# A change to a kernel

A Trainium2 kernel in Tile. Each change is traced through the code before it is run; then its result is given, and at the end why.

## The inputs

From the reference program:

~~~python
kernel_name = 'mk_cond_seq_d1_seqx_r2_a9e13e'
_drawn_inputs = setup_inputs
def setup_inputs(seed: int=0):
    np.random.seed(seed)
    _w = jnp.asarray
    def _rec_inputs():
        import jax
        import jax.numpy as jnp
        _rk = jax.random.key(seed)
        x = 7.22e-05 + 1 * jax.random.normal(jax.random.fold_in(_rk, 1), (2, 2048, 512), jnp.float32)
        _lenS = 2048 - jax.random.randint(jax.random.fold_in(_rk, 7), (2,), 0, max(1, 2048 // 4) + 1, jnp.int32)
        _lenS2 = 2048 - jax.random.randint(jax.random.fold_in(_rk, 8), (2,), 0, max(1, 2048 // 4) + 1, jnp.int32)
        cond_1024 = 0.0061147 + 1.02565 * jax.random.normal(jax.random.fold_in(_rk, 11), (2, 512), jnp.float32)
        return (x, cond_1024)
    x, cond_1024 = _rec_inputs()
    def _L0_cond_setup():
        import jax, jax.numpy as jnp
        import numpy as np
        DIM = 512
        FF_MULT = 2
        EPS = 1e-06
        def _ln(x):
            mu = jnp.mean(x, axis=-1, keepdims=True)
            var = jnp.mean(jnp.square(x - mu), axis=-1, keepdims=True)
            return (x - mu) * jax.lax.rsqrt(var + EPS)
        key = jax.random.key(seed)
        ks = jax.random.split(key, 12)
        b, n, d = (4, 1024, DIM)
        h = FF_MULT * d
        s = lambda fan_in: 1.0 / np.sqrt(fan_in)
        return {'x': jax.random.normal(ks[0], (b, n, d), jnp.float32), 't': jax.random.normal(ks[1], (b, d), jnp.float32), 'ada_w': jax.random.normal(ks[2], (d, 6 * d), jnp.float32) * s(d), 'ada_b': jnp.zeros((6 * d,), jnp.float32), 'ssm_w1': jax.random.normal(ks[3], (d, d), jnp.float32) * s(d), 'ssm_b1': jnp.zeros((d,), jnp.float32), 'ssm_w2': jax.random.normal(ks[4], (d, d), jnp.float32) * s(d), 'ssm_b2': jnp.zeros((d,), jnp.float32), 'ff_w1': jax.random.normal(ks[5], (d, h), jnp.float32) * s(d), 'ff_b1': jnp.zeros((h,), jnp.float32), 'ff_w2': jax.random.normal(ks[6], (h, d), jnp.float32) * s(h), 'ff_b2': jnp.zeros((d,), jnp.float32)}
    _L0_cond_all = _L0_cond_setup()
    _L0_cond_in = {k: v for k, v in _L0_cond_all.items() if k in ('ada_w', 'ada_b', 'ssm_w1', 'ssm_b1', 'ssm_w2', 'ssm_b2', 'ff_w1', 'ff_b1', 'ff_w2', 'ff_b2')}
    del _L0_cond_all
    return {'x': x, 'cond_1024': cond_1024, 'L0_cond_ada_w': _L0_cond_in['ada_w'], 'L0_cond_ada_b': _L0_cond_in['ada_b'], 'L0_cond_ssm_w1': _L0_cond_in['ssm_w1'], 'L0_cond_ssm_b1': _L0_cond_in['ssm_b1'], 'L0_cond_ssm_w2': _L0_cond_in['ssm_w2'], 'L0_cond_ssm_b2': _L0_cond_in['ssm_b2'], 'L0_cond_ff_w1': _L0_cond_in['ff_w1'], 'L0_cond_ff_b1': _L0_cond_in['ff_b1'], 'L0_cond_ff_w2': _L0_cond_in['ff_w2'], 'L0_cond_ff_b2': _L0_cond_in['ff_b2']}
def setup_inputs(seed=0):
    import zlib
    import numpy as np
    out = dict(_drawn_inputs(seed))
    spreads = {'L0_cond_ada_b': (0.0, 0.1),
     'L0_cond_ssm_b1': (0.0, 0.1),
     'L0_cond_ssm_b2': (0.0, 0.1),
     'L0_cond_ff_b1': (0.0, 0.1),
     'L0_cond_ff_b2': (0.0, 0.1)}
    factors = {}
    for name, (base, spread) in spreads.items():
        noise = np.random.default_rng([zlib.crc32(name.encode()), seed]).standard_normal(out[name].shape)
        drawn = base * np.exp(spread * noise) if base else spread * noise
        out[name] = jnp.asarray(drawn.astype(out[name].dtype))
    for name, factor in factors.items():
        out[name] = (out[name] * factor).astype(out[name].dtype)
    return out
~~~

## The kernel

This version passes the check below.

~~~python
from contextlib import ExitStack
import concourse.bass as bass
import concourse.tile as tile
from concourse import bass_isa, mybir
from concourse._compat import with_exitstack
from concourse.masks import make_identity
F32 = mybir.dt.float32
F32R = mybir.dt.float32r
AF = mybir.ActivationFunctionType
ALU = mybir.AluOpType
EPS = 1e-06
class InOrder:
    def __init__(self, tc, engine):
        self.tc, self.engine = tc, engine
    def __getattr__(self, name):
        make = getattr(self.engine, name)
        def issue(*args, **kwargs):
            ins = make(*args, **kwargs)
            if hasattr(ins, "ins"):
                self.tc.keep_in_program_order(ins)
            return ins
        return issue
def run(*jobs):
    jobs = list(jobs)
    while jobs:
        jobs = [job for job in jobs if next(job, job) is not job]
@with_exitstack
def kernel_body(
    ctx: ExitStack,
    tc: tile.TileContext,
    x: bass.AP,
    cond: bass.AP,
    ada_w: bass.AP,
    ada_b: bass.AP,
    w1: bass.AP,
    b1: bass.AP,
    w2: bass.AP,
    b2: bass.AP,
    fw1: bass.AP,
    fb1: bass.AP,
    fw2: bass.AP,
    fb2: bass.AP,
    out: bass.AP,
):
    nc = tc.nc
    pe, act, dve, pool, sp = (
        InOrder(tc, e) for e in (nc.tensor, nc.scalar, nc.vector, nc.gpsimd, nc.sync)
    )
    P = 128
    B, N, D = x.shape
    H = fw1.shape[1]
    KD = D // P
    KH = H // P
    C = 4
    TB = C * P
    NBLK = B * N // TB
    PER_B = N // TB
    NADA = ada_w.shape[1] // D
    const = ctx.enter_context(tc.tile_pool(name="const", bufs=1))
    dram = ctx.enter_context(tc.tile_pool(name="dram", bufs=1, space=bass.MemoryType.DRAM))
    gp = ctx.enter_context(tc.tile_pool(name="gate", bufs=1))
    big = ctx.enter_context(tc.tile_pool(name="big", bufs=5))
    work = ctx.enter_context(tc.tile_pool(name="work", bufs=1))
    small = ctx.enter_context(tc.tile_pool(name="small", bufs=2))
    stage_ctx = ctx.enter_context(ExitStack())
    stage = stage_ctx.enter_context(tc.tile_pool(name="stage", bufs=4))
    ps_h = ctx.enter_context(tc.tile_pool(name="ps_h", bufs=4, space=bass.MemoryType.PSUM))
    ps_o = ctx.enter_context(tc.tile_pool(name="ps_o", bufs=4, space=bass.MemoryType.PSUM))
    x_blk = x.flatten_outer_dims().rearrange("(i p c) d -> i p c d", p=P, c=C)
    out_blk = out.flatten_outer_dims().rearrange("(i p c) d -> i p c d", p=P, c=C)
    def big_tile(name):
        return big.tile([P, C, D], F32, tag="big", name=name)
    def stage_tile(name):
        return stage.tile([P, C, D], F32, tag="stage", name=name)
    def half_tile(name):
        return work.tile([P, D], F32, tag="xn", name=name, bufs=XN)
    def res_tile(name):
        return work.tile([P, D], F32, tag="res", name=name, bufs=2)
    XN, NN, NH = 3, 6, 3
    WARM = (6, 6, 16, 3)
    ident = const.tile([P, P], F32, tag="ident", name="ident")
    make_identity(nc, ident)
    mhalf = const.tile([P, C], F32, tag="mhalf", name="mhalf")
    pool.memset(mhalf, -0.5)
    one = const.tile([P, 1], F32, tag="one", name="one")
    pool.memset(one, 1.0)
    R_ADA = 0
    R_B1 = R_ADA + NADA * KD
    R_FB1 = R_B1 + KD
    ROWS = R_FB1 + KH
    crow = half_tile("crow")[: B * KD, :P]
    rows = half_tile("rows")[:R_B1, :P]
    brows = half_tile("brows")[: ROWS - R_B1, :P]
    sp.dma_start(out=crow, in_=cond.rearrange("b (k p) -> (b k) p", p=P))
    xs = {}
    def load_x(i, pieces=1):
        xs[i] = big_tile(f"x_{i}")
        n = C // pieces
        for c in range(0, C, n):
            sp.dma_start(out=xs[i][:, c : c + n, :], in_=x_blk[i][:, c : c + n, :])
    ada_k = ada_w.rearrange("(k p) n -> p k n", p=P)
    ada = {}
    def load_ada(g, t):
        ada[g] = t
        sp.dma_start(out=t, in_=ada_k[:, :, g * D : (g + 1) * D])
    def ada_tile(name):
        return work.tile([P, C, D], F32, tag="ada", name=name)
    def parts_of(name, w, where=const):
        shape = [P, w.shape[0] // P, w.shape[1]]
        return (
            where.tile(shape, F32R, tag=f"{name}_hi", name=f"{name}_hi"),
            where.tile(shape, F32R, tag=f"{name}_lo", name=f"{name}_lo"),
        )
    def split_w(t, both, r, n, engine=pool):
        hi, lo = (part[:, r, n] for part in both)
        act.activation(hi, t, AF.Copy)
        engine.tensor_tensor(lo, t, hi.bitcast(F32), ALU.subtract)
    def load_w(name, w, r, n, new, pieces=1):
        src = w.rearrange("(k p) n -> p k n", p=P)
        t = new(f"{name}_{r}_{n}")
        m = KD // pieces
        for k in range(0, KD, m):
            sp.dma_start(
                out=t[:, k : k + m, :], in_=src[:, r + k : r + k + m, n : n + D]
            )
        return [
            lambda k=k: split_w(t[:, k, :], parts[name], r + k, slice(n, n + D)) for k in range(KD)
        ]
    parts = {name: parts_of(name, w) for name, w in (("w1", w1), ("w2", w2), ("fw1", fw1))}
    first = [stage_tile("ada_a"), stage_tile("ada_b")]
    w1_t = stage_tile("w1_t")
    w1_k = w1.rearrange("(k p) n -> p k n", p=P)
    chunk = {}
    for kk in range(KD):
        chunk[kk] = first[kk // 2].rearrange("p c (h z) -> p (c h) z", z=P)
        chunk[kk] = chunk[kk][:, kk % 2 * 2 * KD : (kk % 2 + 1) * 2 * KD, :].rearrange(
            "p (g k) z -> p g k z", g=2
        )
        for g in range(2):
            n = g * D + kk * P
            sp.dma_start(out=chunk[kk][:, g], in_=ada_k[:, :, n : n + P])
        if kk == 0:
            sp.dma_start(out=rows, in_=ada_b.rearrange("(k p) -> k p", p=P))
            load_x(0, C)
        sp.dma_start(out=w1_t[:, kk, :], in_=w1_k[:, kk, :])
    sp.dma_start(out=brows[:KD, :], in_=b1.rearrange("(k p) -> k p", p=P))
    sp.dma_start(out=brows[KD:, :], in_=fb1.rearrange("(k p) -> k p", p=P))
    split_w2 = load_w("w2", w2, 0, 0, stage_tile, 2)
    load_x(1)
    load_ada(2, ada_tile("ada_2_0"))
    siluT = const.tile([P, KD, B], F32, tag="siluT", name="siluT")
    pt = ps_o.tile([P, 512], F32, tag="o", name="condT")
    pe.transpose(pt[:, : B * KD], crow, ident[: B * KD, : B * KD])
    act.activation(
        siluT.rearrange("p k b -> p b k"),
        pt[:, : B * KD].rearrange("p (b k) -> p b k", b=B),
        AF.Silu,
    )
    table = small.tile([P, 1], F32, tag="table", name="table", bufs=1)
    act.activation(table, one, AF.Gelu)
    warm = ps_h.tile([P, 512], F32, tag="h", name="warm")
    def warm_up(n):
        for _ in range(n):
            pe.matmul(warm[:, :P], ident, ident, start=True, stop=True)
    colsT = const.tile([P, ROWS], F32, tag="colsT", name="colsT")
    b1T = colsT[:, R_B1:R_FB1]
    fb1T = colsT[:, R_FB1:ROWS]
    adabT = colsT[:, R_ADA:R_B1].rearrange("p (g k) -> p g k", k=KD)
    def columns(t, r):
        pt = ps_o.tile([P, 512], F32, tag="o", name=f"rowsT_{r}")
        n = t.shape[0]
        pe.transpose(pt[:, :n], t, ident[:n, :n])
        act.copy(colsT[:, r : r + n], pt[:, :n])
    mods = {
        which: const.tile([P, 2, KD, B], F32, tag=f"mod{which}", name=f"mod{which}")
        for which in (1, 2)
    }
    gate, kept = {}, {}
    def partial(acc, src, b):
        for k in range(KD):
            if k == 0:
                dve.tensor_scalar(acc, src(k), siluT[:, k, b : b + 1], None, ALU.mult)
            else:
                dve.scalar_tensor_tensor(
                    acc, src(k), siluT[:, k, b : b + 1], acc, ALU.mult, ALU.add
                )
            yield
    def sums(name, acc, n, banks=ps_o, tag="o"):
        pm = banks.tile([P, 512], F32, tag=tag, name=f"pm_{name}")
        for j in range(n):
            pe.matmul(
                pm[:, j : j + 1], acc[:, j * P : (j + 1) * P], one, start=True, stop=True
            )
        return pm
    def first_modulation(kk):
        acc = res_tile(f"acc_{kk}")[:, : 2 * P]
        job = partial(
            acc.rearrange("p (g z) -> p g z", g=2), lambda k: chunk[kk][:, :, k, :], 0
        )
        def rest():
            pm = sums(f"mod1_{kk}", acc, 2)
            for g in range(2):
                act.activation(
                    mods[1][:, g, kk, 0:1],
                    pm[:, g : g + 1],
                    AF.Identity,
                    bias=adabT[:, g, kk : kk + 1],
                )
        return job, rest
    def ada_partial(g, b):
        acc = work.tile([P, D], F32, tag="acc", name=f"acc_{g}_{b}", bufs=1)
        return acc, partial(acc, lambda k: ada[g][:, k, :], b)
    def second_modulation(g):
        acc, job = ada_partial(g, 0)
        def rest():
            pm = sums(f"mod2_{g}", acc, KD, ps_h, "h")
            dve.tensor_tensor(mods[2][:, g - 3, :, 0], pm[:, :KD], adabT[:, g, :], ALU.add)
        return job, rest
    def add_all(out, acc):
        pool.partition_all_reduce(out, acc, P, bass_isa.ReduceOp.add)
    def new_gate(which, b):
        return gp.tile([P, 2, D], F32, tag=f"gate{which}", name=f"gate{which}_{b}")
    def make_gate(which, g, b, acc, t, n):
        add_all(t[:, 0, :], acc)
        row, row2 = half_tile(f"adab_{g}_{b}")[:n], half_tile(f"bias_{g}_{b}")[:n]
        sp.dma_start(
            out=row, in_=ada_b[g * D : (g + 1) * D].unsqueeze(0).to_broadcast([n, D])
        )
        sp.dma_start(out=row2, in_=(b2, fb2)[which - 1].unsqueeze(0).to_broadcast([n, D]))
        def rest():
            dve.tensor_tensor(t[:n, 0, :], t[:n, 0, :], row, ALU.add)
            dve.tensor_tensor(t[:n, 1, :], t[:n, 0, :], row2, ALU.mult)
        return rest
    def first_gate(which, g):
        gate[which] = new_gate(which, 0)
        acc, job = ada_partial(g, 0)
        return job, lambda: make_gate(which, g, 0, acc, gate[which], P)
    def later(b):
        for g in range(NADA):
            load_ada(g, ada_tile(f"ada_{g}_{b}"))
            yield
            acc, job = ada_partial(g, b)
            run(job)
            which = 1 + g // 3
            if g % 3 == 2:
                t = ada[g][:, :2, :]
                rest = make_gate(which, g, b, acc, t, 1)
                yield
                rest()
                kept[which, b] = dram.tile([1, 2, D], F32, tag=f"g{g}_{b}", name=f"g{g}_{b}")
                sp.dma_start(out=kept[which, b], in_=t[:1])
            else:
                row = half_tile(f"mrow_{g}_{b}")
                add_all(row, acc)
                yield
                row = row.rearrange("p (k z) -> p k z", z=P)
                diag = res_tile(f"diag_{g}_{b}").rearrange("p (k z) -> p k z", z=P)
                eye = ident.unsqueeze(1).to_broadcast([P, KD, P])
                dve.tensor_tensor(diag, row, eye, ALU.mult)
                col = small.tile([P, KD], F32, tag="mcol", name=f"mcol_{g}_{b}")
                dve.tensor_reduce(col, diag, mybir.AxisListType.X, ALU.add)
                dve.tensor_tensor(
                    mods[which][:, g % 3, :, b], col, adabT[:, g, :], ALU.add
                )
    def load_gate(which, b):
        gate[which] = new_gate(which, b)
        sp.dma_start(out=gate[which], in_=kept[which, b].to_broadcast([P, 2, D]))
    stat, raw, transit = {}, {}, {}
    def stats(i, which, pieces=1):
        xt = xs[i]
        st = small.tile([P, C, nc.vector.BN_STATS_DIM], F32, tag="st", name=f"st{which}_{i}")
        mv = small.tile([P, C, nc.vector.BN_AGGR_DIM], F32, tag="mv", name=f"mv{which}_{i}")
        ve = small.tile([P, C], F32, tag="ve", name=f"ve{which}_{i}")
        rstd = small.tile([P, C], F32, tag="rstd", name=f"rstd{which}_{i}")
        stat[i, which] = mv, rstd
        n = C // pieces
        for c in range(C + 1):
            if c < C:
                dve.bn_stats(st[:, c, :], xt[:, c, :])
                yield
            if c:
                dve.bn_aggr(mv[:, c - 1, :], st[:, c - 1, :])
                yield
                if c % n == 0:
                    s = slice(c - n, c)
                    dve.tensor_scalar(ve[:, s], mv[:, s, 1], EPS, None, ALU.add)
                    pool.tensor_tensor(rstd[:, s], ve[:, s], mhalf[:, s], ALU.pow)
                    yield
    def norm(i, which, c, t):
        mv, rstd = stat[i, which]
        dve.tensor_scalar(
            t, xs[i][:, c, :], mv[:, c, 0:1], rstd[:, c : c + 1], ALU.subtract, ALU.mult
        )
    def transposed(i, which):
        t = big_tile(f"T{which}_{i}").rearrange("p j z -> p (j z)")
        tv = t.rearrange("p (j c k t) -> p c k j t", j=4, c=C, k=KD)
        for c in range(C):
            xn = half_tile(f"xn{which}_{i}_{c}")
            norm(i, which, c, xn)
            dve.transpose(tv[:, c], xn.rearrange("p (k j t) -> p k j t", j=4, t=32))
            if c == C // 2 - 1:
                yield
        d = dram.tile([4, P, TB], F32, tag="T", name=f"D{which}_{i}", bufs=2)
        sp.dma_start(
            out=d.rearrange("j p z -> p j z"), in_=t.rearrange("p (j z) -> p j z", j=4)
        )
        transit[i, which] = d
    def arrived(i, which):
        d = transit.pop((i, which))
        r = big_tile(f"raw{which}_{i}")
        for j in range(4):
            sp.dma_start(
                out=r[32 * j : 32 * (j + 1)], in_=d[j].rearrange("(q f) z -> f q z", f=32)
            )
        r = r.rearrange("p q (c k t) -> p k c q t", c=C, k=KD)
        raw[i, which] = [r[:, k] for k in range(KD)]
    def add_bias(i, which):
        for c in range(C):
            pool.tensor_tensor(xs[i][:, c, :], xs[i][:, c, :], gate[which][:, 1, :], ALU.add)
    def split(name, tag, bufs, shape, make):
        f = work.tile([P, TB], F32, tag="f", name=f"f_{name}", bufs=2)
        hi = work.tile([P, TB], F32R, tag=f"{tag}hi", name=f"hi_{name}", bufs=bufs)
        lo = work.tile([P, TB], F32R, tag=f"{tag}lo", name=f"lo_{name}", bufs=bufs)
        make(shape(hi))
        make(shape(f))
        dve.tensor_tensor(lo, f, hi.bitcast(F32), ALU.subtract)
        return hi, lo
    ns = {}
    def modulated(i, which, k):
        b = i // PER_B
        src = raw[i, which][k]
        flat = len(src.shape) == 2
        shift, scale = (mods[which][:, s, k, b : b + 1] for s in range(2))
        ns[i, which, k] = split(
            f"n{which}_{i}_{k}",
            "n",
            NN,
            lambda o: o if flat else o.rearrange("p (c q t) -> p c q t", c=C, q=4),
            lambda o: act.activation(o, src, AF.Identity, bias=shift, scale=scale),
        )
    W = {1: ("w1", "w2", b1T, AF.Gelu), 2: ("fw1", "fw2", fb1T, AF.Gelu_apprx_tanh)}
    hs, phs, pos = {}, {}, {}
    def hidden(i, which, m, k, passes=(0, 1)):
        whi, wlo = parts[W[which][0]]
        if k == 0 and 0 in passes:
            phs[m] = ps_h.tile([P, TB], F32, tag="h", name=f"ph{which}_{i}_{m}")
        ph, cols = phs[m], slice(m * P, (m + 1) * P)
        nhi, nlo = ns[i, which, k]
        if 0 in passes:
            pe.matmul(ph, whi[:, k, cols], nhi, start=(k == 0), stop=False)
            pe.matmul(ph, wlo[:, k, cols], nhi, start=False, stop=False)
        if 1 in passes:
            pe.matmul(ph, whi[:, k, cols], nlo, start=False, stop=(k == KD - 1))
    def gelu(i, which, m):
        _, _, bT, func = W[which]
        ph = phs.pop(m)
        hs[i, which, m] = split(
            f"h{which}_{i}_{m}",
            "h",
            NH,
            lambda o: o,
            lambda o: act.activation(o, ph, func, bias=bT[:, m : m + 1]),
        )
    def units(which):
        return KD if which == 1 else KH
    def second(i, which, m, slots=range(C)):
        whi, wlo = parts[W[which][1]]
        last = m == units(which) - 1
        hhi, hlo = hs[i, which, m]
        for c in slots:
            if m == 0:
                pos[i, which, c] = ps_o.tile([P, D], F32, tag="o", name=f"po{which}_{i}_{c}")
            po, cols = pos[i, which, c], slice(c * P, (c + 1) * P)
            pe.matmul(po, hhi[:, cols], whi[:, m, :], start=(m == 0), stop=False)
            pe.matmul(po, hhi[:, cols], wlo[:, m, :], start=False, stop=False)
        for c in slots:
            po, cols = pos[i, which, c], slice(c * P, (c + 1) * P)
            pe.matmul(po, hlo[:, cols], whi[:, m, :], start=False, stop=last)
    def residual(i, which):
        ts = {}
        for c in range(C + 1):
            if c < C:
                ts[c] = res_tile(f"res{which}_{i}_{c}")
                dve.tensor_tensor(ts[c], pos.pop((i, which, c)), gate[which][:, 0, :], ALU.mult)
                yield
            if c:
                c = c - 1
                dve.tensor_tensor(xs[i][:, c, :], xs[i][:, c, :], ts[c], ALU.add)
                if which == 2 and c % 2:
                    s = slice(c - 1, c + 1)
                    sp.dma_start(out=out_blk[i][:, s, :], in_=xs[i][:, s, :])
                yield
    def transposed_pe(i, which, banks, tag):
        xn = big_tile(f"xn{which}_{i}")
        def norms():
            for c in range(C):
                norm(i, which, c, xn[:, c, :])
                yield
        def tile_of(k):
            pt = banks.tile([P, TB], F32, tag=tag, name=f"pt{which}_{i}_{k}")
            for c in range(C):
                pe.transpose(
                    pt[:, c * P : (c + 1) * P], xn[:, c, k * P : (k + 1) * P], ident
                )
            raw.setdefault((i, which), {})[k] = pt
        return norms(), tile_of
    job, rest = first_modulation(0)
    next(job)
    next(job)
    warm_up(WARM[0])
    columns(rows, R_ADA)
    run(job, stats(0, 1, 2))
    for g in (1, 4):
        dve.tensor_scalar(adabT[:, g, :], adabT[:, g, :], 1.0, None, ALU.add)
    warm_up(WARM[1])
    rest()
    warm_up(WARM[2])
    norms, tile_of = transposed_pe(0, 1, ps_o, "o")
    next(norms)
    next(norms)
    split_w(w1_t[:, 0, :], parts["w1"], 0, slice(0, D), dve)
    run(norms)
    tile_of(0)
    warm_up(WARM[3])
    for k in range(KD):
        last = k == KD - 1
        if not last:
            job, rest = first_modulation(k + 1)
            run(job)
        modulated(0, 1, k)
        if not last:
            split_w(w1_t[:, k + 1, :], parts["w1"], k + 1, slice(0, D), dve)
        if k in (1, 2):
            split_w2.pop(0)()
            split_w2.pop(0)()
        for m in range(KD):
            hidden(0, 1, m, k, (0,))
            if not last and m == (3 if k == 0 else 1):
                tile_of(k + 1)
                rest()
                if k == KD - 2:
                    columns(brows, R_B1)
            if last and m % 2:
                for mm in (m - 1, m):
                    hidden(0, 1, mm, k, (1,))
        if not last:
            for m in range(KD):
                hidden(0, 1, m, k, (1,))
        if k == KD - 2:
            run(stats(1, 1))
    todo = load_w("fw1", fw1, 0, 0, stage_tile)
    load_ada(3, stage_tile("ada_3_0"))
    load_ada(4, stage_tile("ada_4_0"))
    todo += load_w("fw1", fw1, 0, D, stage_tile)
    gelu(0, 1, 0)
    norms, tile_of = transposed_pe(1, 1, ps_h, "h")
    run(norms)
    gelu(0, 1, 1)
    second(0, 1, 0)
    tile_of(0)
    tile_of(1)
    job, rest_of_gate = first_gate(1, 2)
    gelu(0, 1, 2)
    run(job)
    rest_of_gate = rest_of_gate()
    load_ada(5, ada_tile("ada_5_0"))
    fw2_todo = load_w("fw2", fw2, 0, 0, big_tile)
    fw2_todo += load_w("fw2", fw2, KD, 0, big_tile)
    second(0, 1, 1)
    tile_of(2)
    tile_of(3)
    gelu(0, 1, 3)
    modulated(1, 1, 0)
    modulated(1, 1, 1)
    second(0, 1, 2)
    modulated(1, 1, 2)
    modulated(1, 1, 3)
    rest_of_gate()
    add_bias(0, 1)
    job, rest = second_modulation(3)
    run(job)
    second(0, 1, 3)
    for _ in range(KD):
        todo.pop(0)()
    run(residual(0, 1))
    seq = []
    for i in range(NBLK):
        if i + 1 < NBLK:
            seq.append((i + 1, 1))
        seq.append((i, 2))
    pending = None
    steps = later(1)
    for j, (i, which) in enumerate(seq):
        K = units(which)
        nxt = seq[j + 1] if j + 1 < len(seq) else None
        for m in range(K):
            for k in range(KD):
                hidden(i, which, m, k)
            if j == 0:
                if m == 0:
                    rest()
                    job, rest = second_modulation(4)
                    run(stats(0, 2))
                if m == 3:
                    tile_of(2)
                    tile_of(3)
            gelu(i, which, m)
            if pending is not None:
                second(*pending)
                pi, pw, pm = pending
                if pm == units(pw) - 1:
                    run(residual(pi, pw))
                    if pw == 2 and pi + 3 < NBLK:
                        load_x(pi + 3)
            pending = (i, which, m)
            if j == 0:
                if m == 0:
                    run(job)
                if m == 1:
                    norms, tile_of = transposed_pe(0, 2, ps_h, "h")
                    run(norms)
                    add_bias(1, 1)
                    for _ in range(KD):
                        todo.pop(0)()
                if m == 2:
                    rest()
                    tile_of(0)
                    tile_of(1)
                    stage_ctx.close()
                    parts["fw2"] = parts_of(
                        "fw2", fw2, ctx.enter_context(tc.tile_pool(name="fw2", bufs=1))
                    )
                if m >= 2:
                    for k in range(2 * m - 4, 2 * m - 2):
                        modulated(0, 2, k)
                if m == 3:
                    job, rest_of_gate = first_gate(2, 5)
                    run(job)
                    rest_of_gate = rest_of_gate()
                    load_x(2)
                    fw2_todo.pop(0)()
                    fw2_todo.pop(0)()
            if j == 1:
                if m == 1:
                    rest_of_gate()
                if fw2_todo:
                    fw2_todo.pop(0)()
            if m == 1 and i == PER_B:
                load_gate(which, 1)
            if j and m == 2:
                add_bias(i, which)
            if which == 1:
                if j and m >= 2:
                    for k in range(2 * m - 4, 2 * m - 2):
                        modulated(i - 1, 2, k)
                if j and m >= 1:
                    next(steps, None)
                continue
            late = i + 2 < NBLK
            if late:
                if m == 1:
                    run(stats(i + 2, 1))
                    moves = transposed(i + 2, 1)
                    next(moves)
                if m == 2:
                    next(moves, None)
                    arrived(i + 2, 1)
                    run(stats(i + 1, 2))
                if m >= 4:
                    modulated(i + 2, 1, m - 4)
                if m == 4:
                    moves = transposed(i + 1, 2)
                    next(moves)
                if m == 5:
                    next(moves, None)
                if m == K - 1:
                    arrived(i + 1, 2)
                if m in (3, 6, 7):
                    next(steps, None)
            elif i + 1 < NBLK:
                if m == 0:
                    run(stats(i + 1, 2))
                if m == 1:
                    moves = transposed(i + 1, 2)
                    next(moves)
                if m == 2:
                    next(moves, None)
                    arrived(i + 1, 2)
                if m >= 6:
                    for k in range(2 * m - 12, 2 * m - 10):
                        modulated(i + 1, 2, k)
    second(*pending)
    run(residual(*pending[:2]))
_INS = [
    "x",
    "cond_1024",
    "L0_cond_ada_w",
    "L0_cond_ada_b",
    "L0_cond_ssm_w1",
    "L0_cond_ssm_b1",
    "L0_cond_ssm_w2",
    "L0_cond_ssm_b2",
    "L0_cond_ff_w1",
    "L0_cond_ff_b1",
    "L0_cond_ff_w2",
    "L0_cond_ff_b2",
]
_OUTS = [((2, 2048, 512), "float32")]
def kernel(**inputs):
    import numpy as _np
    import concourse.bacc as _bacc
    import concourse.tile as _tile
    from concourse import mybir as _mybir
    from concourse.bass_utils import run_bass_kernel_spmd as _run
    nc = _bacc.Bacc("TRN2", target_bir_lowering=False, num_devices=1)
    arrays, args = {}, []
    for name in _INS:
        a = _np.ascontiguousarray(inputs[name])
        arrays[f"in_{name}_dram"] = a
        args.append(
            nc.dram_tensor(
                f"in_{name}_dram", a.shape, _mybir.dt.from_np(a.dtype), kind="ExternalInput"
            ).ap()
        )
    for i, (shape, dtype) in enumerate(_OUTS):
        dt = _mybir.dt.from_np(_np.dtype(dtype))
        args.append(nc.dram_tensor(f"out_{i}_dram", shape, dt, kind="ExternalOutput").ap())
    with _tile.TileContext(nc) as tc:
        kernel_body(tc, *args)
    r = _run(nc, [arrays], core_ids=[0])
    got = tuple(r.results[0][f"out_{i}_dram"] for i in range(len(_OUTS)))
    return got[0]
~~~

## The check

Each version is built for the chip and then run in the instruction-level simulator with its race detector on. The run must end, and the outputs must be finite and agree with the reference within bounds. A version can fail by a data race, a semaphore race, a deadlock, NaN or inf, wrong values, a read of memory that it has not written, or a refusal by the build. The simulator fills memory that was never written with NaN and refuses most reads of bytes that still belong to an earlier tile. Tile gives a tile its slot at its first write; tiles of one tag take their slots in the order in which the code first writes them, while other ready work may be reordered; a deadlock over slots is found when the kernel is built. The race detector takes semaphore waits and drains, with what follows from them, as order. Queue order serves between TensorE's matmuls and transposes, except in the row-tile case below; on another engine it does not order a compute instruction's write after an earlier compute instruction's read, whatever the distance. It also counts as data races, when nothing orders them, two engines on one PSUM bank and 32-partition quadrant, reads included; two matmuls from different row tiles of one tiling mode into one bank and quadrant; and two Pool instructions in which different Q7 cores both read or both write the same 16 partitions, the cores being counted from each operand's start partition. A wait on an engine's compute instruction covers its earlier compute instructions. Most reads of SBUF or PSUM bytes last written under another tensor's name are refused, padding included.

## Change 1, to the kernel above

~~~diff
--- before.py
+++ after.py
@@ -73,11 +73,9 @@
     def stage_tile(name):
         return stage.tile([P, C, D], F32, tag="stage", name=name)
     def half_tile(name):
-        return work.tile([P, D], F32, tag="xn", name=name, bufs=XN)
-    def res_tile(name):
-        return work.tile([P, D], F32, tag="res", name=name, bufs=2)
-    XN, NN, NH = 3, 6, 3
-    WARM = (6, 6, 16, 3)
+        return work.tile([P, D], F32, tag="half", name=name, bufs=5)
+    NN, NH = 6, 3
+    WARM = (8, 8, 2)
     ident = const.tile([P, P], F32, tag="ident", name="ident")
     make_identity(nc, ident)
     mhalf = const.tile([P, C], F32, tag="mhalf", name="mhalf")
@@ -136,12 +134,12 @@
         chunk[kk] = chunk[kk][:, kk % 2 * 2 * KD : (kk % 2 + 1) * 2 * KD, :].rearrange(
             "p (g k) z -> p g k z", g=2
         )
+        if kk == 0:
+            load_x(0, C)
+            sp.dma_start(out=rows, in_=ada_b.rearrange("(k p) -> k p", p=P))
         for g in range(2):
             n = g * D + kk * P
             sp.dma_start(out=chunk[kk][:, g], in_=ada_k[:, :, n : n + P])
-        if kk == 0:
-            sp.dma_start(out=rows, in_=ada_b.rearrange("(k p) -> k p", p=P))
-            load_x(0, C)
         sp.dma_start(out=w1_t[:, kk, :], in_=w1_k[:, kk, :])
     sp.dma_start(out=brows[:KD, :], in_=b1.rearrange("(k p) -> k p", p=P))
     sp.dma_start(out=brows[KD:, :], in_=fb1.rearrange("(k p) -> k p", p=P))
@@ -193,12 +191,27 @@
             )
         return pm
     def first_modulation(kk):
-        acc = res_tile(f"acc_{kk}")[:, : 2 * P]
-        job = partial(
-            acc.rearrange("p (g z) -> p g z", g=2), lambda k: chunk[kk][:, :, k, :], 0
-        )
+        if kk == 0:
+            job = None
+        else:
+            acc = half_tile(f"acc_{kk}")[:, : 2 * P]
+            job = partial(
+                acc.rearrange("p (g z) -> p g z", g=2), lambda k: chunk[kk][:, :, k, :], 0
+            )
         def rest():
-            pm = sums(f"mod1_{kk}", acc, 2)
+            if kk == 0:
+                pm = ps_o.tile([P, 512], F32, tag="o", name=f"pm_mod1_{kk}")
+                for g in range(2):
+                    for k in range(KD):
+                        pe.matmul(
+                            pm[:, g : g + 1],
+                            chunk[kk][:, g, k, :],
+                            siluT[:, k, 0:1],
+                            start=(k == 0),
+                            stop=(k == KD - 1),
+                        )
+            else:
+                pm = sums(f"mod1_{kk}", acc, 2)
             for g in range(2):
                 act.activation(
                     mods[1][:, g, kk, 0:1],
@@ -220,9 +233,9 @@
         pool.partition_all_reduce(out, acc, P, bass_isa.ReduceOp.add)
     def new_gate(which, b):
         return gp.tile([P, 2, D], F32, tag=f"gate{which}", name=f"gate{which}_{b}")
-    def make_gate(which, g, b, acc, t, n):
+    def make_gate(which, g, b, acc, t, row, row2):
+        n = row.shape[0]
         add_all(t[:, 0, :], acc)
-        row, row2 = half_tile(f"adab_{g}_{b}")[:n], half_tile(f"bias_{g}_{b}")[:n]
         sp.dma_start(
             out=row, in_=ada_b[g * D : (g + 1) * D].unsqueeze(0).to_broadcast([n, D])
         )
@@ -234,7 +247,8 @@
     def first_gate(which, g):
         gate[which] = new_gate(which, 0)
         acc, job = ada_partial(g, 0)
-        return job, lambda: make_gate(which, g, 0, acc, gate[which], P)
+        row, row2 = half_tile(f"adab_{g}"), half_tile(f"bias_{g}")
+        return job, lambda: make_gate(which, g, 0, acc, gate[which], row, row2)
     def later(b):
         for g in range(NADA):
             load_ada(g, ada_tile(f"ada_{g}_{b}"))
@@ -244,17 +258,17 @@
             which = 1 + g // 3
             if g % 3 == 2:
                 t = ada[g][:, :2, :]
-                rest = make_gate(which, g, b, acc, t, 1)
+                rest = make_gate(which, g, b, acc, t, ada[g][:1, 2, :], ada[g][:1, 3, :])
                 yield
                 rest()
                 kept[which, b] = dram.tile([1, 2, D], F32, tag=f"g{g}_{b}", name=f"g{g}_{b}")
                 sp.dma_start(out=kept[which, b], in_=t[:1])
             else:
-                row = half_tile(f"mrow_{g}_{b}")
+                row = ada[g][:, 0, :]
                 add_all(row, acc)
                 yield
                 row = row.rearrange("p (k z) -> p k z", z=P)
-                diag = res_tile(f"diag_{g}_{b}").rearrange("p (k z) -> p k z", z=P)
+                diag = half_tile(f"diag_{g}_{b}").rearrange("p (k z) -> p k z", z=P)
                 eye = ident.unsqueeze(1).to_broadcast([P, KD, P])
                 dve.tensor_tensor(diag, row, eye, ALU.mult)
                 col = small.tile([P, KD], F32, tag="mcol", name=f"mcol_{g}_{b}")
@@ -376,20 +390,17 @@
         for c in slots:
             po, cols = pos[i, which, c], slice(c * P, (c + 1) * P)
             pe.matmul(po, hlo[:, cols], whi[:, m, :], start=False, stop=last)
-    def residual(i, which):
+    def residual(i, which, slots=range(C)):
         ts = {}
-        for c in range(C + 1):
-            if c < C:
-                ts[c] = res_tile(f"res{which}_{i}_{c}")
-                dve.tensor_tensor(ts[c], pos.pop((i, which, c)), gate[which][:, 0, :], ALU.mult)
-                yield
-            if c:
-                c = c - 1
-                dve.tensor_tensor(xs[i][:, c, :], xs[i][:, c, :], ts[c], ALU.add)
-                if which == 2 and c % 2:
-                    s = slice(c - 1, c + 1)
-                    sp.dma_start(out=out_blk[i][:, s, :], in_=xs[i][:, s, :])
-                yield
+        for c in slots:
+            ts[c] = half_tile(f"res{which}_{i}_{c}")
+            dve.tensor_tensor(ts[c], pos.pop((i, which, c)), gate[which][:, 0, :], ALU.mult)
+        yield
+        for c in slots:
+            dve.tensor_tensor(xs[i][:, c, :], xs[i][:, c, :], ts[c], ALU.add)
+            if which == 2 and (c % 2 or len(slots) == 1):
+                s = slice(c + 1 - min(len(slots), 2), c + 1)
+                sp.dma_start(out=out_blk[i][:, s, :], in_=xs[i][:, s, :])
     def transposed_pe(i, which, banks, tag):
         xn = big_tile(f"xn{which}_{i}")
         def norms():
@@ -404,24 +415,19 @@
                 )
             raw.setdefault((i, which), {})[k] = pt
         return norms(), tile_of
-    job, rest = first_modulation(0)
-    next(job)
-    next(job)
     warm_up(WARM[0])
     columns(rows, R_ADA)
-    run(job, stats(0, 1, 2))
     for g in (1, 4):
-        dve.tensor_scalar(adabT[:, g, :], adabT[:, g, :], 1.0, None, ALU.add)
+        act.activation(adabT[:, g, :], adabT[:, g, :], AF.Identity, bias=one)
     warm_up(WARM[1])
+    run(stats(0, 1, 2))
+    _, rest = first_modulation(0)
     rest()
+    norms, tile_of = transposed_pe(0, 1, ps_o, "o")
+    run(norms)
+    split_w(w1_t[:, 0, :], parts["w1"], 0, slice(0, D), dve)
+    tile_of(0)
     warm_up(WARM[2])
-    norms, tile_of = transposed_pe(0, 1, ps_o, "o")
-    next(norms)
-    next(norms)
-    split_w(w1_t[:, 0, :], parts["w1"], 0, slice(0, D), dve)
-    run(norms)
-    tile_of(0)
-    warm_up(WARM[3])
     for k in range(KD):
         last = k == KD - 1
         if not last:
@@ -447,36 +453,39 @@
             for m in range(KD):
                 hidden(0, 1, m, k, (1,))
         if k == KD - 2:
-            run(stats(1, 1))
+            job = stats(1, 1)
+            for _ in range(3):
+                next(job)
     todo = load_w("fw1", fw1, 0, 0, stage_tile)
     load_ada(3, stage_tile("ada_3_0"))
     load_ada(4, stage_tile("ada_4_0"))
     todo += load_w("fw1", fw1, 0, D, stage_tile)
+    run(job)
+    job, rest_of_gate = first_gate(1, 2)
+    run(job)
+    rest_of_gate = rest_of_gate()
     gelu(0, 1, 0)
     norms, tile_of = transposed_pe(1, 1, ps_h, "h")
     run(norms)
     gelu(0, 1, 1)
     second(0, 1, 0)
-    tile_of(0)
-    tile_of(1)
-    job, rest_of_gate = first_gate(1, 2)
     gelu(0, 1, 2)
-    run(job)
-    rest_of_gate = rest_of_gate()
     load_ada(5, ada_tile("ada_5_0"))
     fw2_todo = load_w("fw2", fw2, 0, 0, big_tile)
     fw2_todo += load_w("fw2", fw2, KD, 0, big_tile)
     second(0, 1, 1)
-    tile_of(2)
-    tile_of(3)
+    tile_of(0)
+    tile_of(1)
     gelu(0, 1, 3)
     modulated(1, 1, 0)
     modulated(1, 1, 1)
+    rest_of_gate()
+    add_bias(0, 1)
     second(0, 1, 2)
+    tile_of(2)
+    tile_of(3)
     modulated(1, 1, 2)
     modulated(1, 1, 3)
-    rest_of_gate()
-    add_bias(0, 1)
     job, rest = second_modulation(3)
     run(job)
     second(0, 1, 3)
@@ -496,25 +505,33 @@
         for m in range(K):
             for k in range(KD):
                 hidden(i, which, m, k)
+            if j == 1 and m == 0:
+                rest_of_gate()
             if j == 0:
                 if m == 0:
                     rest()
                     job, rest = second_modulation(4)
-                    run(stats(0, 2))
                 if m == 3:
                     tile_of(2)
                     tile_of(3)
-            gelu(i, which, m)
+            done = None
             if pending is not None:
                 second(*pending)
                 pi, pw, pm = pending
                 if pm == units(pw) - 1:
-                    run(residual(pi, pw))
-                    if pw == 2 and pi + 3 < NBLK:
-                        load_x(pi + 3)
+                    done = residual(pi, pw)
+                    next(done)
+            gelu(i, which, m)
+            if done is not None:
+                run(done)
+                if pw == 2 and pi + 3 < NBLK:
+                    load_x(pi + 3)
             pending = (i, which, m)
+            if (i, which) == seq[-1] and m == K - 2:
+                held, pending = pending, None
             if j == 0:
                 if m == 0:
+                    run(stats(0, 2))
                     run(job)
                 if m == 1:
                     norms, tile_of = transposed_pe(0, 2, ps_h, "h")
@@ -541,10 +558,9 @@
                     fw2_todo.pop(0)()
                     fw2_todo.pop(0)()
             if j == 1:
-                if m == 1:
-                    rest_of_gate()
-                if fw2_todo:
-                    fw2_todo.pop(0)()
+                for _ in range(2):
+                    if fw2_todo:
+                        fw2_todo.pop(0)()
             if m == 1 and i == PER_B:
                 load_gate(which, 1)
             if j and m == 2:
@@ -589,8 +605,10 @@
                 if m >= 6:
                     for k in range(2 * m - 12, 2 * m - 10):
                         modulated(i + 1, 2, k)
-    second(*pending)
-    run(residual(*pending[:2]))
+    for c in range(C):
+        for p in (held, pending):
+            second(*p, [c])
+        run(residual(*p[:2], [c]))
 _INS = [
     "x",
     "cond_1024",
~~~

### Trace

1. The diff, hunk by hunk.
 - Tags `xn` (3 slots) and `res` (2) become one tag `half` with 5; `WARM` has three entries.
 - `load_x(0, C)` and the `rows` DMA move ahead of chunk 0.
 - `first_modulation(0)` becomes eight PE matmuls into an `o` bank.
 - `make_gate` receives `row, row2`: half tiles in `first_gate`, parts of `ada[g]` in `later`; `mrow` becomes `ada[g][:, 0, :]` and `diag` a half tile.
 - `residual` takes `slots`, with all products first, then one yield, then the sums.
 - In the start-up, the +1 on `adabT` goes to ACT and `stats(1, 1)` is cut in two. The first gate moves earlier and the `tile_of` calls later.
 - In the main loop, `gelu` follows `second` and `next(done)`; `rest_of_gate` runs at j=1, m=0; fw2 pops go two at a time.
 - The tail has `held` and a per-slot finish.

2. Space and names. Both old tags held [P, D] F32 tiles of 2 KiB, 3+2=5 of them, so `half` takes the same 10 KiB. Every former `res_tile` call (acc, diag, res) now names `half_tile`, `XN` has no remaining reader, and `WARM[3]` is gone with its call. No NameError and no growth.

3. Does the new PE modulation compute the same sum? `chunk[0][:, g, k, :]` is [128,128] F32, contiguous, loaded from `ada_k[:, :, n : n + P]`; the moving operand `siluT[:, k, 0:1]` is [128,1]. For g=0, k runs 0..3 with start at 0 and stop at 3, then g=1 starts. That start clears the bank's written bits, but column 0's group is already complete and its data stays, as the Trainium skill's PSUM page says: bits, not data. Groups are sequential, never interleaved. Contraction over p, summed over k, gives all 512 rows of `ada_w`. `rest` never touches the unset `acc` when kk is 0. Value equal.

4. The +1. `act.activation(adabT[:, g, :], ..., AF.Identity, bias=one)` is x+1 in place over [P,4], F32, with a [P,1] bias written by Pool's memset. It follows the ACT copy in `columns(rows, R_ADA)` and precedes `rest()`, which reads `adabT[:, 1, 0:1]` as bias. These are tile accesses on tracked memory, so Tile puts the semaphore between the same-engine write and read. Group 4 is read later by DVE, also tracked.

5. Since each engine is held in program order, a slot wait can only deadlock if the releasing instruction is written after the new first write. So `half` must be counted in code order.
 - crow, rows, brows: 3. acc_1 and acc_2 make 5. acc_3 at k=2 is the sixth; crow was read by the `condT` transpose and rows by `columns(rows, R_ADA)`, both earlier. brows is read at k=2 after acc_3, but needs no release for it.
 - adab_2 and bias_2 then need two slots: those of rows and acc_1, both long read. They are held until `rest_of_gate()` before `second(0, 1, 2)`. Between lie `transposed_pe` (big tiles) and modulations among others, and no half tile.
 - `run(residual(0, 1))` needs four at once: adab_2 and bias_2 are released by then, as are brows and acc_3, so five are free.

6. Could the gate-2 rows starve a residual? adab_5 and bias_5 are first written by DMA at j=0, m=3. The next residual is (1,1), at j=1, m=0, with four products. 2+4=6 exceeds 5. But `if j == 1 and m == 0: rest_of_gate()` is written after `hidden` and before `second(*pending)`, so DVE reads both rows before `res1_1_*`. That rest waits on Pool's reduction and SP's DMAs, both issued in j=0. The cycle does not form.

7. Later half users. `transposed` writes xn and transposes it at once, so none survives its yield. `diag` is consumed by the next `tensor_reduce`. Between `next(done)` and `run(done)` only `gelu` is written, which uses `f`, `hhi`, `hlo`. Four res tiles are live at most with one spare.

8. `later` with rows in the ada tile. In a g%3==2 step `run(job)` reads all of `ada[g]`; then `add_all(t[:, 0, :], acc)` writes plane 0 and the DMAs write `ada[g][:1, 2, :]` and `[:1, 3, :]`, shape [1,512], so n=1. `rest` reads plane 0, then writes plane 1; planes 2 and 3 are apart from both. Write-after-read against DVE is on tracked tile bytes. In the other branch `row` is read by the `diag` multiply before the next `load_ada` reuses the single `ada` slot, in code order. `kept` is stored before that load too. Both partition starts are 0.

9. PSUM `h`, four slots. After the k loop: ph0..3. gelu 0, 1, 2 are written before `tile_of(0)` and `tile_of(1)`, freeing three; `tile_of(2)`, `tile_of(3)` follow gelu 3 and the modulations of pt0, pt1. In j=0, m=3: ph3, pt2, pt3 live. `warm` has its last write in `warm_up(WARM[2])`, before `hidden(0, 1, 0, 0, (0,))`, and ph3 can take its slot. In `o`: condT, rowsT_0, pm, pt0, then pt1 takes condT's, each evacuated by an earlier ACT line.

10. NH=3. `gelu(m)` now follows `second(m-1)`, which only frees sooner. At start-up gelu 3 needs h0, read by `second(0, 1, 0)` earlier. NN=6: `modulated(1, 1, 2)` needs a slot from block 0's four, all consumed in the k loop.

11. The split `stats(1, 1)`: three `next` calls at k=2, and k=3 does not reassign `job` because of `if not last`. `run(job)` finishes before `first_gate` rebinds it and before `norm(1, 1, ...)`. `stats(0, 2)` still follows the residual of (0,1) and precedes the norms at m=1.

12. Big and stage tiles. fw2 pops: two at j=0, four done by j=1, m=0, six by m=1, so the first fw2 tile is free for `T1_2`. `second(0, 2, 0)` at m=1 needs fw2 row 0, split in j=0. Stage loads reuse ada_a, ada_b, w1_t and w2's tile after reads written earlier.

13. The tail. At (7,2), m=6: `second` of m=5, gelu 6, held=6, pending=None. At m=7 nothing is pending; gelu 7 uses the third h slot. Then for c=0..3 both `second(*p, [c])` add into bank c, with `last` true at m=7, and the residual of [c] reads it. `slice(c + 1 - 1, c + 1)` stores one slot each; with four slots the pairs are (0,1), (2,3). Each output plane is stored once. The PE writes of bank c+1 and DVE's read of bank c are in different banks.

14. Weighing. The riskiest new access is the merged `half` tag against four simultaneous residual products while the gate-2 rows are live; the `rest_of_gate()` placed at j=1, m=0 closes it. Reused ada planes are covered by tracked dependencies. No fault was found, so the forecast is that this version should pass.

Verdict before the run: it passes the check (chance of passing: 89 in 100).

### Result

The version passed the check.

## Why change 1 passed

A near version deadlocked:

~~~text
DeadlockException: Deadlock detected!
Tile res1_1_3_797 (needed by I-798, InstTensorTensor from kernel.py::18) is waiting for a slot of tag 'half' of pool 'work' (bufs=5); all of that tag's slots are held by adab_5_0_756, bias_5_0_757, res1_1_0_791, res1_1_1_793, res1_1_2_795.
Tile po2_0_3_835 (needed by I-836, InstMatmult from kernel.py::18) is waiting for a slot of tag 'o' of pool 'ps_o' (bufs=4); all of that tag's slots are held by po1_1_3_601, po2_0_0_826, po2_0_1_829, po2_0_2_832.
If the tiles on a line above must be live at the same time, raise bufs= for their tag or give some of them another tag.
  line 645, in kernel: with _tile.TileContext(nc) as tc:
~~~

From that version to this one:

~~~diff
--- before.py
+++ after.py
@@ -234,7 +234,7 @@
     def new_gate(which, b):
         return gp.tile([P, 2, D], F32, tag=f"gate{which}", name=f"gate{which}_{b}")
-    def make_gate(which, g, b, acc, t, n):
+    def make_gate(which, g, b, acc, t, row, row2):
+        n = row.shape[0]
         add_all(t[:, 0, :], acc)
-        row, row2 = half_tile(f"adab_{g}_{b}")[:n], half_tile(f"bias_{g}_{b}")[:n]
         sp.dma_start(
             out=row, in_=ada_b[g * D : (g + 1) * D].unsqueeze(0).to_broadcast([n, D])
@@ -248,5 +248,6 @@
         gate[which] = new_gate(which, 0)
         acc, job = ada_partial(g, 0)
-        return job, lambda: make_gate(which, g, 0, acc, gate[which], P)
+        row, row2 = half_tile(f"adab_{g}"), half_tile(f"bias_{g}")
+        return job, lambda: make_gate(which, g, 0, acc, gate[which], row, row2)
     def later(b):
         for g in range(NADA):
@@ -258,5 +259,5 @@
             if g % 3 == 2:
                 t = ada[g][:, :2, :]
-                rest = make_gate(which, g, b, acc, t, 1)
+                rest = make_gate(which, g, b, acc, t, ada[g][:1, 2, :], ada[g][:1, 3, :])
                 yield
                 rest()
@@ -264,5 +265,5 @@
                 sp.dma_start(out=kept[which, b], in_=t[:1])
             else:
-                row = half_tile(f"mrow_{g}_{b}")
+                row = ada[g][:, 0, :]
                 add_all(row, acc)
                 yield
@@ -505,4 +506,6 @@
             for k in range(KD):
                 hidden(i, which, m, k)
+            if j == 1 and m == 0:
+                rest_of_gate()
             if j == 0:
                 if m == 0:
@@ -556,6 +559,4 @@
                     fw2_todo.pop(0)()
             if j == 1:
-                if m == 1:
-                    rest_of_gate()
                 for _ in range(2):
                     if fw2_todo:
~~~

The riskiest place is tag `half`, with 5 slots. `residual` now writes all four products before its first `yield`, and the sums that release them come only in `run(done)`. At `j == 1`, `m == 0` the two gate-row tiles `adab_5` and `bias_5` are still waiting for their reader, so 2 + 4 = 6 tiles would compete for 5 slots. `if j == 1 and m == 0:` with `rest_of_gate()` stands before `second(*pending)` and `next(done)`. DVE therefore reads both rows first, and at most four products are live.

The near version called `rest_of_gate()` under `if m == 1:` instead, after that residual. Its message shows the result: `res1_1_3_797` waits while `adab_5_0_756`, `bias_5_0_757` and three residual products hold all of `half`. The rows' release lay behind the blocked product in DVE's program order. The second line follows from it: `po2_0_3_835` waits while `po1_1_3_601`, which the blocked product reads, is among the holders of `o`. The rule is slot lifetime in code order, given by the code and the message. The build found the cycle, so no program existed.

On a chip. No chip run of this version is shown, and a pass in the simulator leaves that open.

The trace in hindsight. Step 6 decided the deadlock that the near version's message shows: it counted 2+4=6 against 5 at j=1, m=0 and closed that count with the moved `rest_of_gate()`. The near version's message lists exactly those two rows and three products as holders, with the fourth product waiting. The pass settles, for the checker, the doubts on the start-up slots in step 5, the big and PSUM slots in steps 9 and 12, and the per-slot tail in step 13. Steps 4 and 8 rest on Tile tracking same-engine and partial-tile accesses.

To carry over. When a change merges two pool tags or makes a generator write several tiles before releasing any, count every live tile of that tag at each such burst. Include tiles whose last reader is a deferred closure, and check that this reader is written before the burst.
